# A change to a kernel

A Trainium2 kernel in raw Bass. Each change is traced through the code before it is run; then its result is given, and at the end why.

## The inputs

The reference program's inputs, by name, type and shape:

~~~text
x: float32 [16, 128, 256]
ctx_1024: float32 [16, 128, 256]
L0_attn_in_proj_w: float32 [5, 256, 640]
L0_attn_conv_w: float32 [5, 512, 4]
L0_attn_conv_b: float32 [5, 512]
L0_attn_out_proj_w: float32 [5, 512, 256]
L0_attn_ssm_ln_g: float32 [5, 256]
L0_attn_ssm_ln_b: float32 [5, 256]
L0_attn_wq: float32 [256, 1024]
L0_attn_wk: float32 [256, 1024]
L0_attn_wv: float32 [256, 1024]
L0_attn_wo: float32 [1024, 256]
L0_attn_attn_ln_g: float32 [256]
L0_attn_attn_ln_b: float32 [256]
L0_xattn_W_q: float32 [256, 256]
L0_xattn_b_q: float32 [256]
L0_xattn_W_k: float32 [256, 256]
L0_xattn_b_k: float32 [256]
L0_xattn_W_v: float32 [256, 256]
L0_xattn_b_v: float32 [256]
L0_xattn_W_o: float32 [256, 256]
L0_xattn_b_o: float32 [256]
L0_ffn_router_kernel_DE: float32 [256, 8]
L0_ffn_kernel_gating_EDF: float32 [8, 256, 512]
L0_ffn_kernel_up_EDF: float32 [8, 256, 512]
L0_ffn_kernel_down_EFD: float32 [8, 512, 256]
L1_attn_Wq: float32 [256, 256]
L1_attn_Wk: float32 [256, 256]
L1_attn_Wv: float32 [256, 256]
L1_xattn_inv_scale_factor: float32 [1, 1]
L1_xattn_ln1_w: float32 [256]
L1_xattn_ln1_b: float32 [256]
L1_xattn_ln2_w: float32 [256]
L1_xattn_ln2_b: float32 [256]
L1_xattn_ln3_w: float32 [256]
L1_xattn_ln3_b: float32 [256]
L1_xattn_ln4_w: float32 [256]
L1_xattn_ln4_b: float32 [256]
L1_ffn_rhs: float32 [256, 256]
~~~

## The kernel

This version passes the check below. Parts that the changes do not touch are left out, as marked.

~~~python
from contextlib import ExitStack
import concourse.bass as bass
from concourse import mybir
F32 = mybir.dt.float32
F32R = mybir.dt.float32r
BF16 = mybir.dt.bfloat16
I32 = mybir.dt.int32
U32 = mybir.dt.uint32
ALU = mybir.AluOpType
ACT = mybir.ActivationFunctionType
AX = mybir.AxisListType
P = 128
SEQS = 16
D = 256
KD = D // P
GS = 4
# ... lines 17 to 20 left out
STATE = 64
# ... lines 22 to 31 left out
def first_norms(nc, io, mem):
    X, ACTV, ACT_T, ident, neghalf = mem["x"], mem["act"], mem["act_t"], mem["ident"], mem["neghalf"]
# ... lines 34 to 46 left out
    def load(sp, groups):
        for g in groups:
            sp.dma_start(X[:, GS * g:GS * g + GS, :],
# ... lines 50 to 63 left out
    def invert(pool, g):
        rows = slice(GS * g, GS * g + GS)
        pool.wait_ge(var_ready, g + 1)
        pool.tensor_tensor(mv[:, rows, 0], mv[:, rows, 0], mem["neg_one"][:, 0:GS], ALU.mult).then_inc(const_step, 1)
        pool.tensor_tensor(ve[:, rows], ve[:, rows], neghalf[:, 0:GS], ALU.pow).then_inc(const_step, 1)
        pool.wait_ge(const_step, 3 + 2 * g + 2)
        pool.tensor_tensor(mv[:, rows, 0], mv[:, rows, 0], ve[:, rows], ALU.mult).then_inc(rstd_ready, 1)
    def measure(dve, g):
        dve.wait_ge(x_loaded[g], 16)
        for b in range(GS * g, GS * g + GS):
            dve.bn_stats(stats[:, b, :], X[:, b, :]).then_inc(stats_ready, 1)
# ... lines 75 to 85 left out
    def normalise(act, g):
        act.wait_ge(rstd_ready, g + 1)
        for b in range(GS * g, GS * g + GS):
            act.activation(ACTV[:, b, :], X[:, b, :], ACT.Identity, bias=mv[:, b, 0:1],
# ... lines 90 to 94 left out
    def turn(pe, h):
# ... lines 96 to 98 left out
        for s in range(2):
            for k in range(KD):
                col = k * D + s * P
                tr = pe.transpose(psum[6 + h % 2][:, col:col + P],
# ... lines 103 to 106 left out
def split_w_in(pool, mem, layer, part, in_use=None):
# ... lines 108 to 116 left out
def keep_at_work(pe, mem, bank, products):
    ident = mem["ident"]
    for _ in range(products):
        pe.matmul(mem["psum"][bank][:, 0:P], ident[:, :], ident[:, :], start=True, stop=True)
def stage_ssm(nc, ctx, io, mem):
# ... lines 122 to 156 left out
    z_ready = sem("z_ready")
# ... lines 158 to 165 left out
    LAST = SSM_LAYERS - 1
    def last_turned(h):
        return TR if h else XS(2)
    def product_banks(last):
        return (BC, XS(0)) if last else (BC, TR)
# ... lines 171 to 176 left out
    with nc.Block() as block:
# ... lines 178 to 199 left out
        def _(pe):
# ... lines 201 to 244 left out
            def mix_tokens(layer, g, first=False, last=False):
                n = layer * GROUPS + g
                ahead = 1 if last else 2
                pe.wait_ge(bt_copied, n + ahead)
                pe.wait_ge(ct_copied, n + ahead)
                if not (first and g < 2) and not last:
                    pe.wait_ge(tr_low, n * 2 - 2)
                if last:
                    pe.wait_ge(conv_done, n * KI + KI)
                for s in range(GS // 2):
                    for half, bank in enumerate(product_banks(last)):
                        rows = slice(half * STATE, (half + 1) * STATE)
                        mm = pe.matmul(bank[:, s * P:(s + 1) * P], b_t[rows, g % 2, s * P:(s + 1) * P],
                                       c_t[rows, g % 2, s * P:(s + 1) * P], start=True, stop=True,
# ... lines 259 to 286 left out
            keep_at_work(pe, mem, 0, 28)
            for h in range(2):
                start["turn"](pe, h)
            keep_at_work(pe, mem, 0, 12)
# ... lines 291 to 294 left out
            def layer_steps(layer):
                first, last = layer_is(layer, 0), layer_is(layer, LAST)
                for g in range(GROUPS):
# ... lines 298 to 301 left out
                    elif not last:
                        project(layer + 1, 0)
                    mix_tokens(layer, g, first, last and g == GROUPS - 1)
            layers(pe, layer_steps)
            n = LAST * GROUPS + GROUPS - 1
            keep_at_work(pe, mem, 1, 20)
# ... lines 308 to 316 left out
            keep_at_work(pe, mem, 1, 4)
        @block.scalar
        def _(act):
            def front(layer, g, first=False):
# ... lines 321 to 324 left out
                for tile, rows, copied in ((b_t, slice(0, STATE), bt_copied), (c_t, slice(STATE, P), ct_copied)):
                    for half in range(2):
                        op = act.activation(tile[half * STATE:(half + 1) * STATE, g % 2, :],
                                            BC[rows, half * GT // 2:(half + 1) * GT // 2], ACT.Copy)
# ... lines 329 to 339 left out
            def silu(layer, g, chunks, first=False):
                n = layer * GROUPS + g
                for c in chunks:
# ... lines 343 to 345 left out
                    act.activation(u_hi[:, g % 2, c, :], conv[:, c, :], ACT.Silu)
                    act.activation(conv[:, c, :], conv[:, c, :], ACT.Silu).then_inc(u_ready, 1)
# ... lines 348 to 350 left out
            def normalise(layer, g):
                n = layer * GROUPS + g
                act.wait_ge(shift_ready, n + 1)
                for h in range(2):
                    for s in range(2):
                        i = 2 * h + s
                        act.activation(res[:, h, s, :], res[:, h, s, :], ACT.Identity, bias=shift[:, i:i + 1],
                                       scale=rstd[:, i:i + 1]).then_inc(z_ready, 1)
# ... lines 359 to 369 left out
            act.activation(uw[:, 0, 0:1], mem["neg_one"][:, 0:1], ACT.Silu)
# ... lines 371 to 390 left out
            def layer_steps(layer):
                first, last = layer_is(layer, 0), layer_is(layer, LAST)
                for g in range(GROUPS):
                    ahead = (layer, g + 1, first) if g < GROUPS - 1 else None if last else (layer + 1, 0)
# ... lines 395 to 408 left out
                    if g == GROUPS - 1 and not last:
# ... lines 410 to 417 left out
            for i in range(2):
                act.activation(res[:, 0, i, :], res[:, 0, i, :], ACT.Identity, bias=shift[:, i:i + 1],
                               scale=rstd[:, i:i + 1]).then_inc(z_ready, 1)
# ... lines 421 to 426 left out
        def _(dve):
# ... lines 428 to 440 left out
            def decayed(layer, g, last=False):
# ... lines 442 to 445 left out
                for half, bank in enumerate(product_banks(last)):
# ... lines 447 to 449 left out
            def norm(layer, g):
# ... lines 451 to 462 left out
                if not (layer_is(layer, 0) and g == 0):
                    dve.wait_ge(z_ready, n * 4)
# ... lines 465 to 470 left out
            def last_norm():
                n = LAST * GROUPS + GROUPS - 1
                dve.wait_ge(names["ln_loaded"], LAST * 32 + 32)
                for h in range(2):
# ... lines 475 to 483 left out
                    if h == 0:
                        dve.wait_ge(z_ready, n * 4)
# ... lines 486 to 514 left out
            def layer_steps(layer):
                first, last = layer_is(layer, 0), layer_is(layer, LAST)
                for g in range(GROUPS):
                    ahead = (layer, g + 1) if g < GROUPS - 1 else None if last else (layer + 1, 0)
                    if ahead:
                        convolve(*ahead, 0)
                    decayed(layer, g, last and g == GROUPS - 1)
# ... lines 522 to 526 left out
                    if last and g == GROUPS - 1:
# ... lines 528 to 532 left out
                    if g == GROUPS - 1 and not last:
# ... lines 534 to 553 left out
        def _(pool):
# ... lines 555 to 563 left out
            def finish(layer, g, h):
                n = layer * GROUPS + g
                b = g * GS + 2 * h
                pool.wait_ge(z_ready, n * 4 + 2 * h + 2)
# ... lines 568 to 599 left out
            def layer_steps(layer):
                first, last = layer_is(layer, 0), layer_is(layer, LAST)
                for g in range(GROUPS):
                    ahead = (layer, g + 1) if g < GROUPS - 1 else None if last else (layer + 1, 0)
                    before = (layer, g - 1) if g > 0 else None if first else (layer - 1, GROUPS - 1)
                    next_w_in = g == GROUPS - 2 and not last
                    if before:
                        invert(*before)
                    if not last:
# ... lines 609 to 632 left out
HEAD = 64
# ... lines 634 to 636 left out
def stage_self_attention(nc, ctx, io, mem):
    X, ACTV, ACT_T, ident, neghalf, psum = mem["x"], mem["act"], mem["act_t"], mem["ident"], mem["neghalf"], mem["psum"]
# ... lines 639 to 669 left out
    z_ready, zg_ready, shifted, x_ready = sem("z_ready"), sem("zg_ready"), sem("shifted"), sem("x_ready")
# ... lines 671 to 677 left out
    S, JOB, PT = psum[0:2], psum[2:4], psum[4:6]
# ... lines 679 to 693 left out
    def tensor(pe, following):
# ... lines 695 to 714 left out
        for m in range(LAST_TICK + 1):
            if m < TICKS and m % 2 == 0:
# ... lines 717 to 723 left out
                for i in range(4):
                    for par in range(2):
                        rows = slice(par * HEAD, (par + 1) * HEAD)
                        mm = pe.matmul(S[par][:, i * P:(i + 1) * P], q_t[rows, OCT * octet + i, s * P:(s + 1) * P],
                                       k_t[rows, OCT * octet + i, s * P:(s + 1) * P], start=True, stop=True,
# ... lines 729 to 740 left out
            if 0 <= t < TICKS and t % 2 == 1:
# ... lines 742 to 758 left out
                if m == TICKS:
                    pe.wait_ge(masked, TICKS)
                    keep_at_work(pe, mem, 0, 8)
# ... lines 762 to 773 left out
    def scalar(act, following):
# ... lines 775 to 783 left out
        for m in range(LAST_TICK + 1):
            if m < TICKS:
                act.wait_ge(max_ready, m + 1)
                for i in range(4):
                    e = act.activation(prob[:, m % 4, i, :], prob[:, m % 4, i, :], ACT.Exp,
# ... lines 789 to 806 left out
    def vector(dve, following):
# ... lines 808 to 821 left out
        for m in range(LAST_TICK + 1):
            if m < TICKS:
# ... lines 824 to 829 left out
                dve.tensor_reduce(neg_max[:, m % 4, :], prob[:, m % 4, :, :], AX.X, ALU.max,
                                  negate=True).then_inc(max_ready, 1)
            t = m - INVERT
            if 0 <= t < TICKS:
                dve.wait_ge(exp_ready, t + 1)
                dve.reciprocal(inv[:, t % 4, :], total[:, t % 4, :]).then_inc(inv_ready, 1)
# ... lines 836 to 848 left out
            if unit:
# ... lines 850 to 852 left out
                if octet and b >= 2:
                    dve.wait_ge(z_ready, b - 1)
# ... lines 855 to 860 left out
            if unit and unit[2]:
# ... lines 862 to 865 left out
                dve.tensor_scalar(z[:, i, :], res[:, i, :], mv[:, i, 0:1], ve[:, i:i + 1],
                                  ALU.subtract, ALU.mult).then_inc(z_ready, 1)
# ... lines 868 to 871 left out
    def gpsimd(pool, following):
        def finish(b):
            pool.wait_ge(z_ready, b + 1)
            if b > 0:
                pool.wait_ge(x_ready, b)
# ... lines 877 to 879 left out
            pool.tensor_tensor(X[:, b, :], X[:, b, :], zg[:, :], ALU.add).then_inc(x_ready, 1)
# ... lines 881 to 883 left out
        for m in range(LAST_TICK + 1):
# ... lines 885 to 890 left out
            if unit and unit[2]:
# ... lines 892 to 895 left out
                pool.tensor_tensor(X[:, b, :], X[:, b, :], ln_b[:, :], ALU.add).then_inc(shifted, 1)
# ... lines 897 to 900 left out
    return {"tensor": tensor, "scalar": scalar, "vector": vector, "gpsimd": gpsimd, "jobs": HALVES * JOBS, "job_ready": job_ready, "masked": masked,
            "pt_act": pt_act, "pt_dve": pt_dve, "y_added": y_added, "x_ready": x_ready}
def row_of(tensor, index):
    return tensor[:, bass.ds(index, 1), :].rearrange("p a d -> p (a d)")
EXPERTS = 8
FFN = 512
# ... lines 907 to 910 left out
SLOT_TILES = CHOICES * SEQS + EXPERTS - 1
# ... lines 912 to 916 left out
ROWT = 32
TILES = P // ROWT
PAIR = 2
PAIRS = SEQS // PAIR
# ... lines 921 to 948 left out
def turns(phases, first, last):
    places = []
    for phase in phases:
        if phase in BY_SEQ:
# ... lines 953 to 955 left out
        elif phase in BY_PAIR:
            skipped = EARLY if phase in EARLY_TICKS else 0
            places += [(BY_PAIR[phase] + 2 * BEAT * G, G, 0, phase) for G in range(skipped, PAIRS)]
    return [(phase, n, r) for at, n, r, phase in sorted(places) if first <= at < last]
def stage_cross_attention(nc, low, high, io, mem, attention, cross_handles):
    X, ident, neghalf, psum = mem["x"], mem["ident"], mem["neghalf"], mem["psum"]
# ... lines 962 to 998 left out
    centred, z_ready, xb_ready = sem("centred"), sem("z_ready"), sem("xb_ready")
# ... lines 1000 to 1014 left out
    S, PT_BANK = psum[0:4], psum[4:6]
# ... lines 1016 to 1022 left out
    def sync(sp):
        def store_rows(G):
            sp.wait_ge(next_normed, G + 1)
            sp.dma_start(mem["z_rows"][G * PT:(G + 1) * PT].rearrange("(b t) d -> t b d", t=P), next_z[:, :, :]).then_inc(z_stored, 16)
            sp.dma_start(mem["x_rows"][G * PT:(G + 1) * PT].rearrange("(b t) d -> t b d", t=P),
                         X[:, G * PAIR:(G + 1) * PAIR, :]).then_inc(x_stored, 16)
# ... lines 1029 to 1031 left out
        sp.dma_start(X[:, :, :], io["x"].rearrange("b t d -> t b d")).then_inc(mem["attn_ln_loaded"], 16)
# ... lines 1033 to 1044 left out
        for G in range(2, PAIRS):
# ... lines 1046 to 1049 left out
            if G == 3:
                sp.wait_ge(attention["x_ready"], SEQS)
# ... lines 1052 to 1055 left out
        for e in range(PAIRS - 3, EXPERTS):
# ... lines 1057 to 1062 left out
        for G in range(PAIRS - BEHIND - 2, PAIRS):
            store_rows(G)
    def gpsimd(pool, steps):
# ... lines 1066 to 1092 left out
        for phase, n, r in steps:
            at = slice(n * PAIR, (n + 1) * PAIR)
            wide = lambda t: t.unsqueeze(2).broadcast_to([P, PAIR, D])
            if phase == "invert":
                pool.wait_ge(var_ready, n + 1)
                pool.tensor_tensor(rstd[:, at], rstd[:, at], neghalf[:, 0:PAIR], ALU.pow).then_inc(rstd_ready, 1)
                if n == PAIRS - 1:
                    for handle in attention["handles"]:
                        pool.sem_clear(handle)
            elif phase == "norm":
                if n > 0:
                    pool.wait_ge(tr_ready, n)
                pool.tensor_tensor(z[:, :, :], X[:, at, :], wide(mv[:, at, 0]), ALU.subtract).then_inc(centred, 1)
                pool.wait_ge(centred, n + 1)
                pool.wait_ge(rstd_ready, n + 1)
                pool.tensor_tensor(z[:, :, :], z[:, :, :], wide(rstd[:, at]), ALU.mult).then_inc(z_ready, 1)
# ... lines 1109 to 1112 left out
            elif phase == "add_bias":
# ... lines 1114 to 1116 left out
                pool.tensor_tensor(X[:, at, :], X[:, at, :], bo[:, :].unsqueeze(1).broadcast_to([P, PAIR, D]),
                                   ALU.add).then_inc(xb_ready, 1)
# ... lines 1119 to 1122 left out
    def vector(dve, steps):
        def measure(n, stats, mv, ve, stepped, var_ready):
            seqs = range(n * PAIR, (n + 1) * PAIR)
            for b in seqs:
                dve.bn_stats(stats[:, b, :], X[:, b, :]).then_inc(stepped, 1)
# ... lines 1128 to 1133 left out
        for phase, n, r in steps:
# ... lines 1135 to 1140 left out
            elif phase == "measure":
                dve.wait_ge(attention["x_ready"], (n + 1) * PAIR)
# ... lines 1143 to 1177 left out
            elif phase == "norm_next":
# ... lines 1179 to 1182 left out
                for s in range(PAIR):
                    b = n * PAIR + s
                    zn = dve.tensor_scalar(next_z[:, s, :], X[:, b, :], mem["mv"][:, b, 0:1], mem["ve"][:, b:b + 1],
# ... lines 1186 to 1195 left out
            elif phase == "rank":
                if n == 0:
                    dve.wait_ge(logits_copied, PAIRS - 1)
                    dve.wait_ge(consts, mem["rank_consts"])
                mem["rank"](dve, n, slice(0, SEQS - PAIR))
            elif phase == "maxima":
                dve.wait_ge(s_ready[r], n + 1)
                dve.tensor_reduce(neg_max[:, n % 2, r, :], S[r][:, :].rearrange("p (i k) -> p i k", i=4), AX.X,
                                  ALU.max, negate=True).then_inc(max_ready[r], 1)
            elif phase == "invert_sums":
                dve.wait_ge(exp_ready[r], n + 1)
                dve.reciprocal(inv[:, n % 2, r, :], total[:, n % 2, r, :]).then_inc(inv_ready[r], 1)
# ... lines 1208 to 1210 left out
            elif phase == "add":
                dve.wait_ge(y_ready, n + 1)
                dve.wait_ge(xb_ready, n // PAIR + 1)
                dve.tensor_tensor(X[:, n, :], Y, X[:, n, :], ALU.add).then_inc(y_added, 1)
# ... lines 1215 to 1217 left out
    def scalar(act, steps):
        for phase, n, r in steps:
            if phase == "exps":
# ... lines 1221 to 1223 left out
                for i in range(4):
                    e = act.activation(prob[:, n % 2, r, i, :], S[r][:, i * P:(i + 1) * P], ACT.Exp,
# ... lines 1226 to 1240 left out
    def tensor(pe, steps):
        for phase, n, r in steps:
# ... lines 1243 to 1266 left out
            elif phase == "turn_z":
                pe.wait_ge(z_ready, n + 1)
# ... lines 1269 to 1282 left out
            elif phase == "turn_next":
                pe.wait_ge(next_normed, n + 1)
                pe.wait_ge(q_copied, min(n + BEHIND + 1, PAIRS))
# ... lines 1286 to 1291 left out
                if n == PAIRS - 1:
                    keep_at_work(pe, mem, 3, 3)
            elif phase == "logits":
# ... lines 1295 to 1302 left out
                if n == PAIRS - 1:
                    keep_at_work(pe, mem, 3, 18)
            elif phase == "scores":
# ... lines 1306 to 1314 left out
                for c in range(KD):
                    for r in range(TILES):
                        rows = slice(r * ROWT, (r + 1) * ROWT)
                        mm = pe.matmul(S[r][:, c * 2 * P:(c + 1) * 2 * P], q_t[rows, G % 2, c, s * P:(s + 1) * P],
                                       k_t[rows, G % 2, :, c, s * P:(s + 1) * P], start=True, stop=True,
# ... lines 1320 to 1322 left out
                if n == 0:
                    pe.wait_ge(attention["y_added"], 2 * SEQS - 1)
                    keep_at_work(pe, mem, 6, 20)
            elif phase == "turn_probs":
# ... lines 1327 to 1335 left out
                if n == SEQS - 1 and r == 2:
                    keep_at_work(pe, mem, 3, 4)
            elif phase == "outputs":
# ... lines 1339 to 1346 left out
                for i in range(4):
                    c, par = divmod(i, 2)
                    for r in range(TILES):
                        rows = slice(r * ROWT, (r + 1) * ROWT)
                        mm = pe.matmul(OT[rows, c * P:(c + 1) * P],
# ... lines 1352 to 1354 left out
            elif phase == "project_o":
# ... lines 1356 to 1361 left out
                if n == SEQS - 1:
                    keep_at_work(pe, mem, 3, 6)
# ... lines 1364 to 1369 left out
    def following(engine):
        def then(eng, m):
            steps[engine](eng, early_turns(m, phases[engine]))
            if m in LEAD:
                steps[engine](eng, turns(phases[engine], LEAD[m - 1] if m - 1 in LEAD else -1, LEAD[m]))
        return then
# ... lines 1376 to 1379 left out
def stage_experts(nc, ctx, io, mem, cross):
    X, ident, psum = mem["x"], mem["ident"], mem["psum"]
# ... lines 1382 to 1390 left out
    first_hot, second_hot = hots[:, 0, :, :], hots[:, 1, :, :]
    col = {name: sb(name, [P, SEQS]) for name in ("l1", "l2", "sum", "p1", "p2", "at1", "at2", "below", "e2", "e", "gap", "w1", "w2")}
    less, prob, spot = table("less"), table("prob"), table("spot")
    picked = sb("picked", [P, CHOICES, SEQS, EXPERTS])
    share = sb("share", [P, SEQS, EXPERTS])
# ... lines 1396 to 1410 left out
    rows = sb("rows", [P, 3, D])
    rows_hi, rows_lo = kept["rows_hi"], mem["rows_lo"]
    w_hi, w_lo = mem["wide_w"]
    gate, h = sb("gate", [P, 2, FFN]), sb("h", [P, 2, FFN])
# ... lines 1415 to 1431 left out
    share_ready, share_stored, share_at_ready, weighed = sem("share_ready"), sem("share_stored"), sem("share_at_ready"), [sem(f"weighed{i}") for i in range(3)]
    route_step, route_exp, route_done = sem("route_step"), sem("route_exp"), sem("route_done")
# ... lines 1434 to 1456 left out
    def then(dve, op):
        count[0] += 1
        op.then_inc(route_step, 1)
        dve.wait_ge(route_step, count[0])
    def rank(dve, i, seqs):
        shape = [P, seqs.stop - seqs.start, EXPERTS]
        wide = lambda name: col[name][:, seqs].unsqueeze(2).broadcast_to(shape)
        values, value, at, hot = (logit, "l1", "at1", first_hot) if i <= RANKED else (left, "l2", "at2", second_hot)
        stage = i if i <= RANKED else i - RANKED - 1
        if stage == 0:
            then(dve, dve.tensor_reduce(col[value][:, seqs], values[:, seqs, :], AX.X, ALU.max))
        elif stage == 1:
            then(dve, dve.tensor_tensor(cand[:, seqs, :], values[:, seqs, :], wide(value), ALU.is_equal))
        elif stage == 2:
            then(dve, dve.scalar_tensor_tensor(out=cand[:, seqs, :], in0=cand[:, seqs, :], scalar=-float(EXPERTS),
                                               in1=iota[:, seqs, :], op0=ALU.mult, op1=ALU.add))
        elif stage == 3:
            then(dve, dve.tensor_reduce(col[at][:, seqs], cand[:, seqs, :], AX.X, ALU.min))
        elif stage == 4:
            then(dve, dve.tensor_tensor(hot[:, seqs, :], cand[:, seqs, :], wide(at), ALU.is_equal))
        else:
            then(dve, dve.scalar_tensor_tensor(out=left[:, seqs, :], in0=first_hot[:, seqs, :], scalar=-1e30,
# ... lines 1479 to 1485 left out
    def sync(sp):
        sp.wait_ge(share_ready, 1)
        sp.dma_start(share_rows[0:SEQS * P * EXPERTS].rearrange("(b t e) a -> t b (e a)", t=P, e=EXPERTS),
                     share[:, :, :]).then_inc(share_stored, 16)
        sp.wait_ge(rank_ready, 1)
        for G in range(GROUPS):
# ... lines 1492 to 1501 left out
        last = SLOT_TILES - 1
        sp.wait_ge(y_sent[last % 3], 16 * (last // 3) + 16)
        for G in range(PAIRS_EARLY):
            mem["load_pair"](sp, G)
    def gpsimd(pool):
        def fetch_rows(t):
            if t >= 3:
                pool.wait_ge(zt_ready, t - 2)
            pool.indirect_dma_start(out=rows[:, t % 3, :], out_offset=None, in_=z_rows,
# ... lines 1511 to 1517 left out
        def add_rows(t):
# ... lines 1519 to 1521 left out
            else:
                pool.wait_ge(x_stored, 16 * PAIRS)
            pool.indirect_dma_start(out=x_rows, out_offset=bass.IndirectOffsetOnAxis(ap=index[:, t:t + 1], axis=0),
                                    in_=y[:, t % 3, :], in_offset=None, compute_op=ALU.add).then_inc(y_sent[t % 3], 16)
        pool.wait_ge(z_stored, 16 * PAIRS)
# ... lines 1527 to 1541 left out
    def tensor(pe):
# ... lines 1543 to 1551 left out
        keep_at_work(pe, mem, 3, 27)
# ... lines 1553 to 1560 left out
        keep_at_work(pe, mem, 3, 26)
        def turn_rows(t):
# ... lines 1563 to 1572 left out
            for k in range(KD):
                tr = pe.transpose(ZT[:, k * P:(k + 1) * P], rows[:, t % 3, k * P:(k + 1) * P], ident[:, :])
# ... lines 1575 to 1577 left out
                pe.wait_ge(w_split[i], t * KD + k + 1)
                mm = product(pe, bank[:, :], [x[:, t % 2, k, :] for x in (rows_hi, rows_lo)],
                             [x[:, i, k, :] for x in (w_hi, w_lo)], k == 0, k == KD - 1)
            mm.then_inc(ready, 1)
        def turn_h(t):
            pe.wait_ge(h_ready, t + 1)
            if t >= 2:
                pe.wait_ge(ht_copied, t - 1)
            for f in range(KF):
                tr = pe.transpose(HT[t % 2][:, f * P:(f + 1) * P], h[:, t % 2, f * P:(f + 1) * P], ident[:, :])
            tr.then_inc(ht_ready, 1)
        def down(t, at):
            pe.wait_ge(ht_copied, t + 1)
            if t >= 1:
                pe.wait_ge(y_copied, t)
            for f in range(KF):
                mm = pe.matmul(Y, h_t[:, t % 2, f, :], W[:, bass.ds(at + (DOWN_AT + f * D), D)],
                               start=(f == 0), stop=(f == KF - 1))
            mm.then_inc(down_ready, 1)
        pe.wait_ge(weights_at_ready, 1)
        ahead = offset(pe, 0)
# ... lines 1599 to 1604 stand in the diff
                pe.wait_ge(rows_split, t + 1)
                if t >= 2:
                    pe.wait_ge(silu_ready, t - 1)
                widen(t, 0, GATE[t % 2], gate_ready)
            if t >= 1:
                turn_h(t - 1)
            if t < SLOT_TILES:
                if t >= 2:
                    pe.wait_ge(h_ready, t - 1)
                widen(t, 1, UP[t % 2], up_ready)
            if t + 1 < SLOT_TILES:
                turn_rows(t + 1)
            if t >= 1:
                down(t - 1, previous)
            previous = here
            if t + 1 < SLOT_TILES:
                ahead = offset(pe, t + 1)
        QK, FT, SCALES = GATE[(SLOT_TILES - 2) % 2], UP[(SLOT_TILES - 2) % 2], HT[(SLOT_TILES - 2) % 2]
        pe.wait_ge(l_loaded, 64)
        for i in range(KD):
            for j in range(KD):
                mm = pe.matmul(QK[:, i * D:(i + 1) * D], wq[:, j, i * P:(i + 1) * P], wk[:, j, :], start=(j == 0), stop=(j == KD - 1))
        mm.then_inc(qk_ready, 1)
        pe.wait_ge(w_step, 9)
        for c in range(KD):
            for k in range(KD):
                tr = pe.transpose(FT[:, :].bitcast(BF16)[:, k * D + c * P:k * D + (c + 1) * P],
                                  wfq[:, c, k * P:(k + 1) * P], mem["ident_bf"][:, :])
        tr.then_inc(wtr_ready, 1)
        for c in range(KD):
            mm = pe.matmul(SCALES[:, c * P:(c + 1) * P], ones[:, :], diag[:, c, :], start=True, stop=True)
        mm.then_inc(scales_ready, 1)
        keep_at_work(pe, mem, 0, 18)
    def scalar(act):
        act.wait_ge(route_exp, 1)
        act.activation(prob[:, :, :], less[:, :, :], ACT.Exp).then_inc(route_done, 1)
        act.wait_ge(route_exp, 2)
        act.activation(col["e2"][:, :], col["below"][:, :], ACT.Exp).then_inc(route_done, 1)
        act.wait_ge(consts, CONSTS)
        act.wait_ge(reached_ready, 1)
        act.activation(token[:, :, 1, :], reached[:, :, :], ACT.Copy, scale=lane_no[:, 0:1]).then_inc(token_lane, 1)
# ... lines 1646 to 1653 stand in the diff
                act.wait_ge(up_ready, t - 1)
            act.activation(rows_hi[:, t % 2, :, :], ZT.rearrange("p (k t) -> p k t", k=KD), ACT.Copy).then_inc(zt_copied, 1)
        def copy_keys(t):
            if turns_context(t):
                act.wait_ge(rows_split, t + 1)
                b = t - C_TURN
                if b == 0:
                    act.wait_ge(p_loaded, 96)
                for k in range(KD):
                    act.activation(ck_t[:, k, b * P:(b + 1) * P], CT[:, k * P:(k + 1) * P], ACT.Identity, bias=gains[:, 3, k:k + 1],
                                   scale=gains[:, 2, k:k + 1]).then_inc(ck_copied, 1)
        def normalise_context(b):
            if b == 0:
                act.wait_ge(c_shift_ready, 1)
            if b >= 2:
                act.wait_ge(ct_ready, b - 1)
            act.activation(cn[:, (C_TURN + b) % 2, :], context[:, b, :], ACT.Identity, bias=c_shift[:, b:b + 1],
                           scale=c_rstd[:, b:b + 1]).then_inc(cn_ready, 1)
        def silu(t):
            act.wait_ge(gate_ready, t + 1)
            if t >= 2:
                act.wait_ge(h_ready, t - 1)
            act.activation(gate[:, t % 2, :], GATE[t % 2][:, :], ACT.Silu).then_inc(silu_ready, 1)
        def split_high(t, at, i):
            if t >= 1:
                act.wait_ge((gate_ready, up_ready)[i], t)
            for k in range(KD):
                act.activation(w_hi[:, i, k, :], W[:, bass.ds(at + ((GATE_AT, UP_AT)[i] + k * FFN), FFN)],
                               ACT.Copy).then_inc(hi_ready[i], 1)
        def copy_h(t):
            act.wait_ge(ht_ready, t + 1)
            if t >= 2:
                act.wait_ge(down_ready, t - 1)
            act.activation(h_t[:, t % 2, :, :], turned_h(t), ACT.Copy).then_inc(ht_copied, 1)
        def copy_y(t):
            act.wait_ge(down_ready, t + 1)
            if t >= 3:
                act.wait_ge(y_sent[t % 3], 16 * (t // 3))
            act.wait_ge(weighed[t % 3], 16 * (t // 3) + 16)
            act.activation(y[:, t % 3, :], Y, ACT.Copy, scale=weight[:, t:t + 1]).then_inc(y_copied, 1)
        act.wait_ge(x_stored, 16 * PAIRS)
        act.wait_ge(weights_at_ready, 1)
        at = offset(act, 0)
        for e in range(EXPERTS):
# ... lines 1698 to 1703 stand in the diff
            if more:
                at = offset(act, t + 1)
            if t == 0:
                split_high(1, at, 0)
            if t < SLOT_TILES:
                silu(t)
            if t >= 1 and h_on_act(t):
                copy_h(t - 1)
            if more:
                if t > 0:
                    split_high(t + 1, at, 0)
                copy_rows(t + 1)
                split_high(t + 1, at, 1)
                copy_keys(t + 1)
            if t >= 1:
                copy_y(t - 1)
            if turns_context(t + 2):
                normalise_context(t + 2 - C_TURN)
        QK, FT, SCALES = GATE[(SLOT_TILES - 2) % 2], UP[(SLOT_TILES - 2) % 2], HT[(SLOT_TILES - 2) % 2]
        act.wait_ge(qk_ready, 1)
        act.activation(mem["qk"], QK[:, :].rearrange("p (k n) -> p k n", k=KD), ACT.Copy).then_inc(prepared, 1)
        act.wait_ge(wtr_ready, 1)
# ... lines 1726 to 1729 left out
    def vector(dve):
        wide = lambda name: col[name][:, :].unsqueeze(2).broadcast_to([P, SEQS, EXPERTS])
        dve.wait_ge(cross["logits_copied"], PAIRS)
# ... lines 1733 to 1735 left out
        dve.tensor_tensor(either[:, 0:SEQS, :], first_hot, second_hot, ALU.add).then_inc(either_ready, 1)
        dve.tensor_tensor(less[:, :, :], logit[:, :, :], wide("l1"), ALU.subtract).then_inc(route_exp, 1)
        dve.tensor_tensor(col["below"][:, :], col["l2"][:, :], col["l1"][:, :], ALU.subtract).then_inc(route_exp, 1)
        dve.wait_ge(rank_ready, 1)
        held = RANK[:, SEQS * EXPERTS:].unsqueeze(2).broadcast_to([P, EXPERTS, SEQS])
        then(dve, dve.tensor_tensor(over[:, :, :], held, fills[:, :].unsqueeze(1).broadcast_to([P, EXPERTS, SEQS]), ALU.is_gt))
        then(dve, dve.tensor_reduce(tiles[:, :], over[:, :, :], AX.X, ALU.add))
        then(dve, dve.tensor_tensor(carried[:, :, :], before_e[:, :, :],
                               tiles[:, :].unsqueeze(1).broadcast_to([P, EXPERTS, EXPERTS]), ALU.mult))
        then(dve, dve.tensor_reduce(base[:, :], carried[:, :, :], AX.X, ALU.add))
        then(dve, dve.tensor_tensor(spot[:, :, :], RANK[:, 0:SEQS * EXPERTS].rearrange("p (b e) -> p b e", b=SEQS),
                               base[:, :].unsqueeze(1).broadcast_to([P, SEQS, EXPERTS]), ALU.add))
        then(dve, dve.tensor_tensor(picked[:, :, :, :], hots[:, :, :, :],
                               spot[:, :, :].unsqueeze(1).broadcast_to([P, CHOICES, SEQS, EXPERTS]), ALU.mult))
        then(dve, dve.tensor_reduce(pos[:, :], picked[:, :, :, :].rearrange("p c b e -> p (c b) e"), AX.X, ALU.add))
        then(dve, dve.tensor_copy(pos_int[:, :], pos[:, :]))
        then(dve, dve.tensor_scalar(lane_int[:, :], pos_int[:, :], P - 1, None, ALU.bitwise_and))
# ... lines 1753 to 1759 left out
            hot = dve.tensor_scalar(lane_hot[:, n, :], lane[:, :], in_tile[:, n:n + 1], None, ALU.is_equal)
            if i % HOTS_AT_ONCE == HOTS_AT_ONCE - 1:
                hot.then_inc(hot_ready, 1)
        later = EXPERTS - 1
        then(dve, dve.tensor_tensor(passed[:, :, :], tile_start[:, 0:SLOT_TILES].unsqueeze(2).broadcast_to([P, SLOT_TILES, later]),
                               base[:, 1:].unsqueeze(1).broadcast_to([P, SLOT_TILES, later]), ALU.is_ge))
        dve.wait_ge(sum_ready, 1)
        then(dve, dve.tensor_copy(summed[:, :, :], SUM.rearrange("p (a t) -> p a t", a=3)))
        then(dve, dve.scalar_tensor_tensor(out=numbered[:, :], in0=summed[:, 0, :], scalar=float(P), in1=summed[:, 1, :],
                                      op0=ALU.mult, op1=ALU.add))
        then(dve, dve.scalar_tensor_tensor(out=spared[:, :], in0=summed[:, 2, :], scalar=spare[:, 0:1], in1=numbered[:, :],
                                      op0=ALU.mult, op1=ALU.subtract))
        dve.scalar_tensor_tensor(out=index[:, :], in0=spared[:, 1:], scalar=spare[:, 0:1], in1=spared[:, 0:SLOT_TILES],
                                 op0=ALU.add, op1=ALU.subtract).then_inc(index_ready, 1)
        then(dve, dve.tensor_reduce(expert_of[:, :], passed[:, :, :], AX.X, ALU.add))
        dve.tensor_scalar(weights_at[:, :], expert_of[:, :], float(EXPERT_COLS), None, ALU.mult).then_inc(weights_at_ready, 1)
        dve.wait_ge(index_ready, 1)
        dve.scalar_tensor_tensor(out=share_at[:, :], in0=index[:, :], scalar=float(EXPERTS), in1=expert_of[:, :],
                                 op0=ALU.mult, op1=ALU.add).then_inc(share_at_ready, 1)
        dve.wait_ge(route_done, 2)
        then(dve, dve.tensor_reduce(col["sum"][:, :], prob[:, :, :], AX.X, ALU.add))
# ... lines 1781 to 1793 stand in the diff
                dve.wait_ge(down_ready, t - 1)
            dve.tensor_copy(h_t[:, t % 2, :, :], turned_h(t)).then_inc(ht_copied, 1)
        def split_low(t, at, i, k):
            dve.wait_ge(hi_ready[i], t * KD + k + 1)
            dve.tensor_tensor(w_lo[:, i, k, :], W[:, bass.ds(at + ((GATE_AT, UP_AT)[i] + k * FFN), FFN)],
                              w_hi[:, i, k, :].bitcast(F32), ALU.subtract).then_inc(w_split[i], 1)
        def rows_low(t):
            dve.wait_ge(zt_copied, t + 1)
            dve.tensor_tensor(rows_lo[:, t % 2, :, :], ZT.rearrange("p (k t) -> p k t", k=KD),
                              rows_hi[:, t % 2, :, :].bitcast(F32), ALU.subtract).then_inc(rows_split, 1)
        def fuse(t):
            dve.wait_ge(silu_ready, t + 1)
            dve.wait_ge(up_ready, t + 1)
            if t >= 2:
                dve.wait_ge(ht_ready, t - 1)
            dve.tensor_tensor(h[:, t % 2, :], gate[:, t % 2, :], UP[t % 2][:, :], ALU.mult).then_inc(h_ready, 1)
        def measure_context(t):
            seqs = range(2 * t - 2, 2 * t)
            dve.wait_ge(c_loaded[seqs[0] // GS], 16)
            for b in seqs:
                dve.bn_stats(c_stats[:, b, :], context[:, b, :]).then_inc(c_measured, 1)
            dve.wait_ge(c_measured, 4 * t - 2)
            for b in seqs:
                dve.bn_aggr(c_mv[:, b, :], c_stats[:, b, :]).then_inc(c_measured, 1)
        def value_of_context(b):
            dve.wait_ge(cn_ready, b + 1)
            if b == 0:
                dve.wait_ge(p_loaded, 96)
            dve.scalar_tensor_tensor(out=wt[:, b % KD, :], in0=context[:, b, :], scalar=c_mv[:, b, 0:1], in1=rows4[:, 0, :],
                                     op0=ALU.subtract, op1=ALU.mult).then_inc(cv_ready, 1)
            dve.wait_ge(cv_ready, 2 * b + 1)
            dve.scalar_tensor_tensor(out=cv[:, b, :], in0=wt[:, b % KD, :], scalar=c_rstd[:, b:b + 1], in1=rows4[:, 1, :],
                                     op0=ALU.mult, op1=ALU.add).then_inc(cv_ready, 1)
        done = [0]
        def step(op):
            done[0] += 1
            op.then_inc(w_step, 1)
            dve.wait_ge(w_step, done[0])
        W_SCALE = C_TURN + SEQS + 1
        dve.wait_ge(weights_at_ready, 1)
        at = offset(dve, 0)
        for i in range(2):
# ... lines 1836 to 1841 stand in the diff
                copy_h(t - 1)
            if more:
                at = offset(dve, t + 1)
                split_low(t + 1, at, 0, 0)
            if t == 0:
                rows_low(1)
            if t < SLOT_TILES:
                fuse(t)
            if more:
                if t > 0:
                    rows_low(t + 1)
                split_low(t + 1, at, 0, 1)
                for k in range(KD):
                    split_low(t + 1, at, 1, k)
            if 1 <= t <= SEQS // 2:
                measure_context(t)
            elif t == SEQS // 2 + 1:
                dve.wait_ge(c_measured, 2 * SEQS)
                dve.tensor_scalar(c_rstd[:, :], c_mv[:, :, 1], EPS, None, ALU.add).then_inc(c_var_ready, 1)
            elif t == SEQS // 2 + 3:
                dve.wait_ge(c_rstd_ready, 1)
                dve.scalar_tensor_tensor(out=c_shift[:, :], in0=c_mv[:, :, 0], scalar=-1.0, in1=c_rstd[:, :],
# ... lines 1864 to 1866 left out
            elif t == W_SCALE:
                dve.wait_ge(l_loaded, 64)
                dve.wait_ge(cv_ready, 2 * SEQS)
                step(dve.tensor_reduce(w_amax[:, :], wf[:, :, :], AX.X, ALU.max, apply_absolute_value=True))
                step(dve.tensor_scalar(w_scale[:, :], w_amax[:, :], 1e-12, 1.0 / INT8_MAX, ALU.max, ALU.mult))
                step(dve.reciprocal(w_inv[:, :], w_scale[:, :]))
# ... lines 1873 to 1881 left out
            elif t == W_SCALE + 4:
                step(dve.reciprocal(inv_factor[:, :], factor[:, :]))
# ... lines 1884 to 1889 left out
CHAIN = {name: at for at, name in (
# ... lines 1891 to 1894 left out
    (408, "copy_cprobs"), (410, "cmaxima"), (415, "coutputs"), (433, "norm_o"), (437, "square_sums"), (446, "measure_o"),
    (456, "invert_o"), (462, "gain_o"), (475, "add_o"), (493, "norm_f"), (499, "measure_f"), (505, "invert_f"), (531, "scale_f"),
    (532, "quantise"), (532, "turn_f"), (544, "copy_f"), (571, "multiply"), (583, "store"), (675, "add_f"))}
APART = 60
BETWEEN = {("cscores", PAIRS - 2): 14, ("turn_cprobs", PAIRS - 2): 4, ("cscores", PAIRS - 1): 5, ("turn_cprobs", PAIRS - 1): 7,
           ("multiply", PAIRS - 3): 10, ("turn_f", PAIRS - 2): 3, ("multiply", PAIRS - 2): 22, ("turn_f", PAIRS - 1): 2}
def in_turn(*phases):
    places = sorted((CHAIN[phase] + APART * G, G, phase) for phase in phases for G in range(PAIRS))
    return [(phase, G) for _, G, phase in places]
def pair_norm(nc, ctx, mem, name):
# ... lines 1905 to 1907 left out
    for what in ("measured", "var_ready", "neg_mean_ready", "rstd_ready", "shift_ready", "z_ready"):
# ... lines 1909 to 1926 left out
def pair_apply(act, norm, G, row, out):
    act.wait_ge(norm["shift_ready"], G + 1)
    for i in range(PAIR):
        b = G * PAIR + i
        act.activation(out(i), row(i), ACT.Identity, bias=norm["shift"][:, b:b + 1],
                       scale=norm["ve"][:, b:b + 1]).then_inc(norm["z_ready"], 1)
def stage_second_layer(nc, ctx, io, mem, out):
    X, ident, psum = mem["x"], mem["ident"], mem["psum"]
    sb = lambda name, shape, dt=F32: ctx.enter_context(nc.sbuf_tensor("l_" + name, shape, dt))
    sem = lambda name: mem["sems"]("l_" + name)
    ck_t, cv, rows, gains, scaled = (mem[k] for k in ("ck_t", "cv", "rows4", "gains", "scaled"))
    wv = mem["l_w"][:, 2, :].rearrange("p (k n) -> p k n", k=KD)
    qk, wfq_t, col_scale = mem["qk"], mem["wfq_t"], mem["col_scale"]
    norm_a, norm_x, norm_o, norm_f = (pair_norm(nc, ctx, mem, "l" + n) for n in "axof")
# ... lines 1941 to 1959 left out
    og_ready, xb_ready, x_ready = sem("og_ready"), sem("xb_ready"), sem("x_ready")
    wide = lambda i: rows[:, i, :].unsqueeze(1).broadcast_to([P, PAIR, D])
# ... lines 1962 to 1970 left out
    TR, Q, S, O, CT, CS, CO, F = psum
    V, PROB_T, CPROB_T = TR, S, CS
    halves = lambda bank: bank[:, :].rearrange("p (a n) -> p a n", a=2)
    x_pair = lambda G: X[:, G * PAIR:(G + 1) * PAIR, :]
    x_row = lambda G: lambda i: X[:, G * PAIR + i, :]
    with nc.Block() as block:
        @block.sync
        def _(sp):
            for G in range(PAIRS_EARLY, PAIRS):
                mem["load_pair"](sp, G)
            for G in range(PAIRS - 1):
                sp.wait_ge(fx_ready, G + 1)
                sp.dma_start(out[G * PAIR:(G + 1) * PAIR].rearrange("b t d -> t b d"), x_pair(G)).then_inc(stored, 16)
            for i in range(PAIR):
                sp.wait_ge(fx_ready, PAIRS + i)
                sp.dma_start(out[SEQS - PAIR + i], X[:, SEQS - PAIR + i, :]).then_inc(stored, 16)
            sp.wait_ge(stored, 16 * (PAIRS - 1 + PAIR))
        @block.gpsimd
        def _(pool):
# ... lines 1990 to 1993 left out
            for phase, G in in_turn("invert_a", "invert_x", "add_b4", "invert_o", "gain_o", "invert_f", "add_f"):
# ... lines 1995 to 1998 left out
                elif phase == "add_b4":
                    pool.wait_ge(norm_x["z_ready"], (G + 1) * PAIR)
                    pool.tensor_tensor(x_pair(G), x_pair(G), wide(3), ALU.add).then_inc(xb_ready, 1)
                elif phase == "invert_o":
                    pair_invert(pool, norm_o, G, neg_one)
                elif phase == "gain_o" and G < PAIRS - 1:
                    pool.wait_ge(norm_o["z_ready"], (G + 1) * PAIR)
                    pool.tensor_tensor(o[:, G % 2, :, :], o[:, G % 2, :, :], wide(2), ALU.mult).then_inc(og_ready, 1)
                elif phase == "invert_f":
                    pair_invert(pool, norm_f, G, neg_one)
                elif phase == "add_f" and G < PAIRS - 1:
# ... lines 2010 to 2012 left out
        def _(pe):
# ... lines 2014 to 2032 left out
            keep_at_work(pe, mem, 0, 21)
            for phase, G in in_turn("turn_a", "project_q", "project_v", "scores", "turn_probs", "outputs", "turn_x", "cscores",
                                    "turn_cprobs", "coutputs", "turn_f", "multiply"):
                if phase == "turn_a":
                    pe.wait_ge(norm_a["z_ready"], (G + 1) * PAIR)
# ... lines 2038 to 2070 left out
                elif phase == "turn_x":
                    pe.wait_ge(norm_x["z_ready"], (G + 1) * PAIR)
# ... lines 2073 to 2083 left out
                elif phase == "coutputs":
                    pe.wait_ge(cpt_copied, G + 1)
                    if G > 0:
                        pe.wait_ge(norm_o["z_ready"], G * PAIR)
# ... lines 2088 to 2100 left out
                keep_at_work(pe, mem, 1, BETWEEN.get((phase, G), 0))
        @block.scalar
        def _(act):
            def exponentials(bank, probs, maxima, sums, G, ready):
                for s in range(PAIR):
                    b = G * PAIR + s
                    e = act.activation(probs[:, s, :], bank[:, s * P:(s + 1) * P], ACT.Exp, bias=maxima[:, b:b + 1],
# ... lines 2108 to 2110 left out
            for phase, G in in_turn("norm_a", "copy_zt", "copy_q", "copy_v", "exps", "copy_probs", "norm_x", "copy_cq", "cexps",
                                    "copy_cprobs", "norm_o", "norm_f", "quantise", "copy_f"):
# ... lines 2113 to 2163 left out
                elif phase == "norm_o":
                    if G >= 2:
                        act.wait_ge(x_ready, G - 1)
                    pair_apply(act, norm_o, G, lambda i: CO[:, i * D:(i + 1) * D], lambda i: o[:, G % 2, i, :])
# ... lines 2168 to 2185 left out
        def _(dve):
            def maxima(bank, to, G, ready):
                dve.tensor_reduce(to[:, G * PAIR:(G + 1) * PAIR], bank[:, 0:PT].rearrange("p (s k) -> p s k", s=PAIR), AX.X, ALU.max,
# ... lines 2189 to 2191 left out
            for phase, G in in_turn("measure_a", "maxima", "invert_sums", "add", "measure_x", "cmaxima", "square_sums", "measure_o",
                                    "add_o", "measure_f", "scale_f", "quantise", "store"):
# ... lines 2194 to 2201 left out
                elif phase == "invert_sums":
                    dve.wait_ge(exp_ready, G + 1)
                    dve.reciprocal(inv[:, at], total[:, at]).then_inc(inv_ready, 1)
                elif phase == "add":
                    dve.wait_ge(inv_ready, G + 1)
                    dve.wait_ge(o_ready, G + 1)
                    for i in range(PAIR):
                        b = G * PAIR + i
                        dve.scalar_tensor_tensor(out=X[:, b, :], in0=O[:, i * D:(i + 1) * D], scalar=inv[:, b:b + 1], in1=X[:, b, :],
                                                 op0=ALU.mult, op1=ALU.add).then_inc(added, 1)
                elif phase == "measure_x":
                    dve.wait_ge(added, (G + 1) * PAIR)
                    pair_measure(dve, norm_x, G, x_row(G))
                    widen_var(norm_x, at, 1.0 + EPS, EPS * EPS)
                elif phase == "cmaxima":
                    dve.wait_ge(cs_ready, G + 1)
                    maxima(CS, cneg_max, G, cmax_ready)
                elif phase == "square_sums":
                    dve.wait_ge(cexp_ready, G + 1)
                    dve.scalar_tensor_tensor(out=csquare[:, at], in0=ctotal[:, at], scalar=EPS, in1=ctotal[:, at],
                                             op0=ALU.mult, op1=ALU.mult).then_inc(csquare_ready, 1)
                elif phase == "measure_o":
                    dve.wait_ge(co_ready, G + 1)
# ... lines 2225 to 2234 stand in the diff
                elif phase == "measure_f":
                    dve.wait_ge(x_ready, G + 1)
                    pair_measure(dve, norm_f, G, x_row(G))
                    widen_var(norm_f, at, 1.0, EPS)
                elif phase == "scale_f":
                    dve.wait_ge(norm_f["z_ready"], (G + 1) * PAIR)
                    dve.tensor_reduce(amax[:, at], zf[:, G % 2, :, :], AX.X, ALU.max, apply_absolute_value=True).then_inc(q_step, 1)
                    dve.wait_ge(q_step, 3 * G + 1)
                    dve.tensor_scalar(scale[:, at], amax[:, at], 1e-12, 1.0 / INT8_MAX, ALU.max, ALU.mult).then_inc(q_step, 1)
                    dve.wait_ge(q_step, 3 * G + 2)
                    dve.reciprocal(inv_scale[:, at], scale[:, at]).then_inc(q_step, 1)
                elif phase == "quantise" and G < QUANTISED_ON_ACT:
                    dve.wait_ge(q_step, 3 * G + 3)
                    if G > 0:
                        dve.wait_ge(ftr_ready, G)
                    for i in range(PAIR):
                        b = G * PAIR + i
                        dve.tensor_scalar(t1[:, i, :], zf[:, G % 2, i, :], inv_scale[:, b:b + 1], MAGIC, ALU.mult,
                                          ALU.add).then_inc(quantised, 1)
                elif phase == "store":
                    dve.wait_ge(fy_ready, G + 1)
                    if G >= 2:
                        dve.wait_ge(fx_ready, G - 1)
                    for i in range(PAIR):
# ... lines 2259 to 2262 left out
                        if G == PAIRS - 1:
                            dve.wait_ge(fy_scaled, b + 1)
                            dve.wait_ge(fx_ready, PAIRS - 1 + i)
                            dve.tensor_tensor(X[:, b, :], X[:, b, :], product_out[:, G % 2, i, :], ALU.add).then_inc(fx_ready, 1)
def decoder(nc, io, out):
    ctx = ExitStack()
    with ctx:
        sb = lambda name, shape, dt=F32: ctx.enter_context(nc.sbuf_tensor(name, shape, dt))
        sem = lambda name: ctx.enter_context(nc.semaphore(name))
        mem = {"psum": [ctx.enter_context(nc.psum_tensor(f"bank{i}", [P, BANK], F32)) for i in range(8)]}
# ... lines 2273 to 2291 left out
        mem["x_loaded"] = [sem(f"x_loaded{G}") for G in range(PAIRS)]
# ... lines 2293 to 2458 left out
~~~

## The check

Each version is built for the chip and then run in the instruction-level simulator with its race detector on. The run must end, and the outputs must be finite and agree with the reference within bounds. A version can fail by a data race, a semaphore race, a deadlock, NaN or inf, wrong values, a read of memory that it has not written, or a refusal by the build. The simulator fills memory that was never written with NaN and refuses most reads of bytes that still belong to an earlier tile. The race detector takes semaphore waits and drains, with what follows from them, as order. Queue order serves between TensorE's matmuls and transposes, except in the row-tile case below; on another engine it does not order a compute instruction's write after an earlier compute instruction's read, whatever the distance. It also counts as data races, when nothing orders them, two engines on one PSUM bank and 32-partition quadrant, reads included; two matmuls from different row tiles of one tiling mode into one bank and quadrant; and two Pool instructions in which different Q7 cores both read or both write the same 16 partitions, the cores being counted from each operand's start partition. A wait on an engine's compute instruction covers its earlier compute instructions. Most reads of SBUF or PSUM bytes last written under another tensor's name are refused, padding included.

## Change 1, to the kernel above

~~~diff
--- before.py
+++ after.py
@@ -1599,6 +1599,7 @@
         turn_rows(0)
         for e in range(EXPERTS):
             pe.wait_ge(mem["expert_loaded"][e], 16)
+        keep_at_work(pe, mem, 3, 4)
         for t in range(SLOT_TILES + 1):
             if t < SLOT_TILES:
                 here = ahead
@@ -1646,8 +1647,6 @@
         of_choice = lambda x, b: x.rearrange("p (c b) t -> p c b t", c=CHOICES)[:, :, b, :]
         for b in range(SEQS):
             act.activation(of_choice(token[:, :, 0, :], b), of_choice(reached[:, :, :], b), ACT.Copy, scale=float(b)).then_inc(token_seq, 1)
-        act.wait_ge(route_exp, 3)
-        act.activation(col["e"][:, :], col["gap"][:, :], ACT.Exp).then_inc(route_done, 1)
         def copy_rows(t):
             act.wait_ge(zt_ready, t + 1)
             if t >= 2:
@@ -1698,6 +1697,9 @@
             act.wait_ge(mem["expert_loaded"][e], 16)
         for i in range(2):
             split_high(0, at, i)
+        act.wait_ge(route_exp, 3)
+        act.activation(col["e"][:, :], col["gap"][:, :], ACT.Exp).then_inc(route_done, 1)
+        act.activation(gate[:, 1, 0:SEQS], col["gap"][:, :], ACT.Silu)
         copy_rows(0)
         for t in range(SLOT_TILES + 1):
             more = t + 1 < SLOT_TILES
@@ -1781,13 +1783,6 @@
         then(dve, dve.reciprocal(col["p1"][:, :], col["sum"][:, :]))
         then(dve, dve.tensor_tensor(col["p2"][:, :], col["e2"][:, :], col["p1"][:, :], ALU.mult))
         dve.tensor_tensor(col["gap"][:, :], col["p2"][:, :], col["p1"][:, :], ALU.subtract).then_inc(route_exp, 1)
-        dve.wait_ge(route_done, 3)
-        then(dve, dve.tensor_scalar(col["sum"][:, :], col["e"][:, :], 1.0, None, ALU.add))
-        then(dve, dve.reciprocal(col["w1"][:, :], col["sum"][:, :]))
-        then(dve, dve.tensor_tensor(col["w2"][:, :], col["e"][:, :], col["w1"][:, :], ALU.mult))
-        then(dve, dve.tensor_tensor(first_hot, first_hot, wide("w1"), ALU.mult))
-        then(dve, dve.tensor_tensor(second_hot, second_hot, wide("w2"), ALU.mult))
-        dve.tensor_tensor(share[:, :, :], first_hot, second_hot, ALU.add).then_inc(share_ready, 1)
         def copy_h(t):
             dve.wait_ge(ht_ready, t + 1)
             if t >= 2:
@@ -1836,6 +1831,13 @@
             for k in range(KD):
                 split_low(0, at, i, k)
         rows_low(0)
+        dve.wait_ge(route_done, 3)
+        then(dve, dve.tensor_scalar(col["sum"][:, :], col["e"][:, :], 1.0, None, ALU.add))
+        then(dve, dve.reciprocal(col["w1"][:, :], col["sum"][:, :]))
+        then(dve, dve.tensor_tensor(col["w2"][:, :], col["e"][:, :], col["w1"][:, :], ALU.mult))
+        then(dve, dve.tensor_tensor(first_hot, first_hot, wide("w1"), ALU.mult))
+        then(dve, dve.tensor_tensor(second_hot, second_hot, wide("w2"), ALU.mult))
+        dve.tensor_tensor(share[:, :, :], first_hot, second_hot, ALU.add).then_inc(share_ready, 1)
         for t in range(SLOT_TILES + 1):
             more = t + 1 < SLOT_TILES
             if t >= 1 and not h_on_act(t):
@@ -2225,10 +2227,16 @@
                     pair_measure(dve, norm_o, G, lambda i: CO[:, i * D:(i + 1) * D])
                     dve.wait_ge(csquare_ready, G + 1)
                     dve.tensor_tensor(norm_o["ve"][:, at], norm_o["mv"][:, at, 1], csquare[:, at], ALU.add).then_inc(norm_o["var_ready"], 1)
+                elif phase == "add_o" and G == PAIRS - 1:
+                    dve.wait_ge(xb_ready, G + 1)
+                    for i in range(PAIR):
+                        b = G * PAIR + i
+                        dve.wait_ge(norm_o["z_ready"], b + 1)
+                        dve.tensor_tensor(o[:, G % 2, i, :], o[:, G % 2, i, :], rows[:, 2, :], ALU.mult).then_inc(og_ready, 1)
+                        dve.wait_ge(og_ready, PAIRS + i)
+                        last = dve.tensor_tensor(X[:, b, :], X[:, b, :], o[:, G % 2, i, :], ALU.add)
+                    last.then_inc(x_ready, 1)
                 elif phase == "add_o":
-                    if G == PAIRS - 1:
-                        dve.wait_ge(norm_o["z_ready"], SEQS)
-                        dve.tensor_tensor(o[:, G % 2, :, :], o[:, G % 2, :, :], wide(2), ALU.mult).then_inc(og_ready, 1)
                     dve.wait_ge(og_ready, G + 1)
                     dve.wait_ge(xb_ready, G + 1)
                     dve.tensor_tensor(x_pair(G), x_pair(G), o[:, G % 2, :, :], ALU.add).then_inc(x_ready, 1)
~~~

### Trace

1. Hunks in order.
 - Hunk A (PE): four matmuls into PSUM bank 3, columns 0:128, after `turn_rows(0)` and the `expert_loaded` waits.
 - Hunk B (ACT): removes the `route_exp` 3 wait and the Exp of `gap` into `e`, with the third `route_done` increment.
 - Hunk C (ACT): puts these back after `split_high(0, ...)`, and adds a Silu of `gap` into `gate[:, 1, 0:SEQS]`.
 - Hunk D (DVE): removes the `route_done` 3 wait, five `then` operations and the `share` add with `share_ready`.
 - Hunk E (DVE): puts the same block back after `rows_low(0)`.
 - Hunk F (DVE, second layer): the last `add_o` goes row by row; it touches `o`, `X`, `og_ready`, `x_ready`, `norm_o["z_ready"]`.

2. Hunk A. Who could still be reading bank 3? `pe.wait_ge(weights_at_ready, 1)` stands before `turn_rows(0)`. On DVE, `weights_at` comes after the reads of `RANK` (into `over`, `spot`) and of `SUM` (into `summed`), each closed by `then`. The DVE read of `SUM` waits on `sum_ready`, and ACT's token work feeds that chain. So routing reads of any bank are ordered before these matmuls, wherever those aliases lie.

3. Could bank 3 be `ZT`, just filled by `turn_rows(0)` and about to be read by `copy_rows(0)`? The bank map is left out. The printed banks are GATE (2), UP (2), HT (2), ZT and Y, eight in all. The final `keep_at_work(pe, mem, 0, 18)` runs while ACT may read `GATE[1]`, `UP[1]` and `HT[1]` (SLOT_TILES = 32 + 7 = 39, and 37 % 2 = 1), so bank 0 is none of those. A layout with bank 3 as an UP or GATE bank fits. In that case its next writer is a `widen`, on the same PE queue with start on k = 0. No printed line places ZT at bank 3, so no fault can be shown. Operands: `ident` fp32 by `ident` fp32, 128 columns, as in the earlier calls.

4. Hunks B and C, counts. `route_done` gets 1 from `prob`, 2 from `e2`, and 3 from `e`, all on ACT in program order. DVE waits 2 before `sum`, and 3 in hunk E. `route_exp` reaches 3 at `gap`, which DVE issues before any `split_low`. So ACT's moved wait needs only DVE work that does not need the moved Exp.

5. Which ordering goes with the removed ACT wait? `split_high(0, at, i)` now may run before `gap` is made. It writes `w_hi` after `weights_at_ready` and `expert_loaded`. DVE between `weights_at` and `gap` touches `share_at` and `col` entries, and neither reads nor writes `w_hi`. Between the old and new places stand ACT's waits `x_stored`, `weights_at_ready` and the expert loads, none printed as depending on `e`.

6. The new Silu. It reads `gap` (written by DVE, ordered by `route_exp` 3) and writes `gate[:, 1, 0:16]`, fp32, SBUF, shape [P, 16] on both sides. Nobody reads these bytes until `silu(1)` rewrites all of `gate[:, 1, :]`. Is write after write on ACT ordered? Queue order alone would not do. `silu(1)` waits `gate_ready` 2; PE's `widen(1, 0, ...)` waited `rows_split` 2; `rows_low(1)` waited `zt_copied` 2; that is `copy_rows(1)` on ACT, issued after the new Silu. A wait on an ACT instruction covers earlier ones, so the chain closes. `fuse(1)` waits `silu_ready` 2.

7. Hunks D and E, the `then` counter. `count[0]` rises in the order of the calls, and the moved block remains the last `then` use in `vector`; `step` has its own `w_step`. Increments and waits stay paired. `wide` is the lambda of `vector` and nothing printed rebinds it. `first_hot` and `second_hot` were read by `either` and `picked` on DVE; the DVE waits before the block follow those reads. On `either` and the other `col` values nothing is overwritten earlier than before.

8. Does the later `share` deadlock? DVE must now pass `split_low(0, ...)` and `rows_low(0)` first.
 - `split_low(0)` waits `hi_ready[i]` up to 2, from ACT's `split_high(0)`, which precedes ACT's `route_exp` 3 wait.
 - `rows_low(0)` waits `zt_copied` 1, from `copy_rows(0)`, issued after Exp and Silu, which need only `gap`.
 - `copy_rows(0)` waits `zt_ready` 1, from PE's `turn_rows(0)`, which needs the gather of tile 0 on Pool.
 - SP's first line is `sp.wait_ge(share_ready, 1)`, so anything SP issues in this stage now comes after the gather.

9. Follow that ring: could the gather need SP or `share`? `fetch_rows(0)` has no `zt_ready` wait (t < 3) and reads `z_rows`, gated by `z_stored` from the previous stage. The Pool lines between `z_stored` and its loop are left out; a wait on `share_stored` ahead of `fetch_rows(0)` would close a cycle, but no printed line shows one. `index_ready` is given by DVE before the moved block. `expert_loaded` is taken here as loaded by the previous stage's sync, whose printed loop `for e in range(PAIRS - 3, EXPERTS)` fits; its body is left out. The users of `share`, `weighed` in `copy_y(0)`, come at trip t = 1, after the moved block.

10. Loop trips after the move. At t = 0 PE waits `rows_split` 1, given before the moved block, and runs `widen(0, ...)`; DVE does the share block, then `split_low(1, ...)`. ACT's `copy_rows(1)` needs `zt_ready` 2, not `share`. At t = 1 ACT reaches `copy_y(0)`: `weighed[0]` 16 needs `share_stored`, hence DVE's block, already past. A middle trip and the last (t = 39) are unchanged.

11. Hunk F, counts. PAIRS = 8, PAIR = 2. Pool's `gain_o` runs for G < 7, so it gives 7 to `og_ready`. DVE's G = 6 `add_o` waited 7. For G = 7: i = 0, b = 14, waits `z_ready` 15; the multiply makes `og_ready` 8; wait `PAIRS + 0` = 8. i = 1, b = 15, waits 16; `og_ready` 9; wait 9. Since Pool's 7 were already awaited, only DVE's own increments meet 8 and 9, so no ambiguity arises.

12. Hunk F, bytes. `z_ready` 15 is ACT's write of `o[:, 1, 0, :]`; ACT may then still write `o[:, 1, 1, :]`, which the i = 0 operations do not touch. `xb_ready` 8 covers Pool's `add_b4` on both X rows. ACT's write of `o[:, 1]` at G = 7 waited `x_ready` 6, after DVE's G = 5 read. `last.then_inc(x_ready, 1)` sits on b = 15; `measure_f` waits `x_ready` 8, and a wait on that instruction covers the unmarked add for b = 14. The total stays 8.

13. Hunk F, operands. `rows[:, 2, :]` is [P, D], the same row that `wide(2)` broadcast; `value_of_context` waited `p_loaded` for this tensor earlier on DVE. All inputs are SBUF, fp32, starting at partition 0, so the Trainium skill's VectorE hang rule on inputs in different quadrants is not met.

14. Weighing. No printed line gives a fault. The riskiest new dependence is SP's `share_ready` now standing behind the first gather; `fetch_rows(0)` waiting on nothing from `share` in print is what leaves it open. The riskiest new access is the Silu into `gate[:, 1, 0:SEQS]`, closed by `act.wait_ge(gate_ready, t + 1)` through `zt_copied`. Remaining doubt is bank 3's unseen owner and the hidden Pool order. The forecast is a pass.

Verdict before the run: it passes the check (chance of passing: 85 in 100).

### Result

The version passed the check. It also gave the right result on a Trainium2 chip.

## Why change 1 passed

A near version failed with a data race:

~~~text
RaceCondition: Single-core race (core 0)
READ(e_e) without proper synchronization with prior op WRITE(e_e) which is Activation instruction #1228, but this READ is only synchronized with Activation instructions through #1223.
Prior Instruction I-10094 : ACT Activation wait:S[s_attn_hi_ready]>=3 out=[dt.float32@e_e_set:[[16, 128], [1, 16]]] in=[dt.float32@e_gap_set:[[16, 128], [1, 16]], 0, 1, 0] func=ActivationFunctionType.Exp  update:S[s_tr_low]++1
Current Instruction I-10095 : ACT Activation out=[dt.float32@e_gate_set+512:[[1024, 128], [1, 16]]] in=[dt.float32@e_e_set:[[16, 128], [1, 16]], 0, 1, 0] func=ActivationFunctionType.Silu 
~~~

From that version to this one:

~~~diff
--- before.py
+++ after.py
@@ -1700,5 +1700,5 @@
         act.wait_ge(route_exp, 3)
         act.activation(col["e"][:, :], col["gap"][:, :], ACT.Exp).then_inc(route_done, 1)
-        act.activation(gate[:, 1, 0:SEQS], col["e"][:, :], ACT.Silu)
+        act.activation(gate[:, 1, 0:SEQS], col["gap"][:, :], ACT.Silu)
         copy_rows(0)
         for t in range(SLOT_TILES + 1):
~~~

The easiest place to break is the added warm-up, `act.activation(gate[:, 1, 0:SEQS], col["gap"][:, :], ACT.Silu)`, directly behind the Exp on ACT. It reads `gap`, the Exp's input, rather than `e`, its output. DVE wrote `gap` with `.then_inc(route_exp, 1)`, and `act.wait_ge(route_exp, 3)` stands before both activations, so the read is ordered. Two reads of `gap` do not conflict.

The near version differs only in that operand: its Silu read `col["e"]`. The message pairs I-10094, the Exp writing `e_e` (#1228), with I-10095, the Silu reading it, ordered on ACT only through #1223. No wait stood between them. The deciding rule comes from the message and the check's text: semaphore waits and drains count as order, and ACT's queue order does not. The Trainium skill's VectorE page likewise reports stale same-engine reads, with a ScalarE accumulator output used as the next `scale` among them. This exact pair on a chip: not run.

The Silu's output is scratch. `silu(1)` overwrites it after `gate_ready` 2, a chain that passes through `zt_copied` from a copy issued after the warm-up. The real consumer of `e` is on DVE behind `dve.wait_ge(route_done, 3)`, which the Exp itself increments.

The trace in hindsight. The forecast was right. Step 6 decided it: it closed the read of `gap` by `route_exp` 3, and the write into `gate` by `gate_ready` 2, `rows_split` 2 and `zt_copied` 2. It did not name the neighbouring hazard, a read of the Exp's fresh output, but the operand it quoted avoids it. Step 3 on bank 3's owner, step 7 on the last use of `then`, and step 9 on Pool's order and the expert loads leaned on left-out lines or inference. The run settles that the four matmuls into bank 3 raised no reported race and that the later `share` block closed no cycle. The bank's owner stays unprinted.

To carry over. When a warm-up activation is added behind another ACT instruction, check that it reads none of that instruction's output without a wait, and that its scratch output is ordered before the next write there.
